# A change to a kernel

A Trainium2 kernel in Tile for eight cores. Each change is traced through the code before it is run; then its result is given, and at the end why.

## The inputs

From the reference program:

~~~python
kernel_name = 'mk_adaln_d1_jaxref_r8_d82fc0'
~~~

The reference program's inputs, by name, type and shape, before any split over the cores:

~~~text
L0_attn_x: bfloat16 [8, 1024, 128]
L0_attn_W1: bfloat16 [128, 128]
L0_attn_b1: bfloat16 [128]
L0_attn_W2: bfloat16 [128, 16]
L0_attn_b2: bfloat16 [16]
L0_attn_W3: bfloat16 [128, 16]
L0_attn_b3: bfloat16 [16]
L0_attn_Wl1: bfloat16 [128, 128]
L0_attn_bl1: bfloat16 [128]
L0_attn_Wl2: bfloat16 [128, 128]
L0_attn_bl2: bfloat16 [128]
L0_attn_Wf1: bfloat16 [256, 128]
L0_attn_bf1: bfloat16 [128]
L0_attn_Wf2: bfloat16 [128, 128]
L0_attn_bf2: bfloat16 [128]
L0_attn_state_init: bfloat16 [1, 128, 16]
L0_attn_A: bfloat16 [128, 16]
L0_ffn_W1: bfloat16 [8, 128, 512]
L0_ffn_b1: bfloat16 [8, 512]
L0_ffn_W2: bfloat16 [8, 512, 128]
L0_ffn_b2: bfloat16 [8, 128]
L0_ffn_Wr: bfloat16 [128, 8]
L0_ffn_br: bfloat16 [8]
L0_c: bfloat16 [8, 128]
L0_wmod: bfloat16 [128, 768]
~~~

## The kernel

This version passes the check below. Lines that stand in the diff are not repeated here, as marked.

~~~python
from concourse import bass, mybir
BF = mybir.dt.bfloat16
F16 = mybir.dt.float16
F32 = mybir.dt.float32
I32 = mybir.dt.int32
ACT = mybir.ActivationFunctionType
ALU = mybir.AluOpType
AX = mybir.AxisListType
ET = mybir.EngineType
NJ = 4
T = NJ * 128
# ... lines 12 to 17 stand in the diff
def run(gen):
    while True:
        try:
            next(gen)
        except StopIteration as e:
            return e.value
def weave(main, fill, ratio, skip=0):
    res = [None, None]
    alive = [True, True]
    def step(k, g):
        if alive[k]:
            try:
                next(g)
            except StopIteration as e:
                res[k], alive[k] = e.value, False
    n, acc = 0, 0.0
    while alive[0]:
        step(0, main)
        n += 1
        if n > skip:
            acc += ratio
            while acc >= 1:
                step(1, fill)
                acc -= 1
    while alive[1]:
        step(1, fill)
    return res
def kernel(tc, ins, outs):
    nc = tc.nc
    out = outs[0]
    V, S, G, PE = nc.vector, nc.scalar, nc.gpsimd, nc.tensor
    P = lambda k: ins["L0_attn_" + k]
    F = lambda k: ins["L0_ffn_" + k]
    from contextlib import ExitStack
    with ExitStack() as st:
        cp = st.enter_context(tc.sbuf_pool(name="const", bufs=1))
        wp = st.enter_context(tc.sbuf_pool(name="work", bufs=2))
# ... lines 55 to 91 stand in the diff
        b2p = cp.tile([128, 128], BF, name="b2p")
        warm = cp.tile([128, 512], F16, name="warm")
        V.memset(warm[:], 0.0)
        eps = cp.tile([128, 1], F32, name="eps")
        V.memset(eps[:], 1e-5)
        identb = cp.tile([128, 128], BF, name="identb")
        V.tensor_scalar(identb[:], io_f[:], 0.0, None, op0=ALU.is_equal)
        ident = cp.tile([128, 128], F16, name="ident")
# ... lines 100 to 106 stand in the diff
        io_j = cp.tile([128, 8], F32, name="io_j")
        G.iota(io_j[:], [[-16, 8]], base=0, channel_multiplier=1, allow_small_or_imprecise_dtypes=True)
        rev8 = cp.tile([128, 8], F32, name="rev8")
        G.iota(rev8[:], [[-1, 8]], base=8, channel_multiplier=0, allow_small_or_imprecise_dtypes=True)
        rev_p = cp.tile([128, 1], F32, name="rev_p")
        G.iota(rev_p[:], [[0, 1]], base=8, channel_multiplier=-1, allow_small_or_imprecise_dtypes=True)
        def ln_stats(src, tag):
            bs = wp.tile([128, NJ, 6], F32, name="bs" + tag, tag="bs")
            mv = wp.tile([128, NJ, 2], F32, name="mv" + tag, tag="mv")
            for j in range(NJ):
                V.bn_stats(bs[:, j, :], src[:, j, :])
            for j in range(NJ):
                V.bn_aggr(mv[:, j, :], bs[:, j, :])
            return mv
        def ln_rstd(mv, tag):
            lv = wp.tile([128, NJ], F32, name="lv" + tag, tag="lv")
            S.activation(lv[:], mv[:, :, 1], ACT.Ln, bias=eps[:])
            r = wp.tile([128, NJ], F32, name="r" + tag, tag="ln_r")
            S.activation(r[:], lv[:], ACT.Exp, scale=-0.5)
            return r
        def ln_apply(src, dst, mv, r, j):
# ... lines 128 to 179 stand in the diff
        H = cp.tile([128, 16, 8], F16, name="H")
        sgn = cp.tile([128, 16], F32, name="sgn")
        Zn = cp.tile([128, 128, 16], BF, name="Zn")
        Znf = Zn[:].rearrange("k j n -> k (j n)")
        W2rep = cp.tile([128, 128], BF, name="W2rep")
        W3rep = cp.tile([128, 128], BF, name="W3rep")
        na = cp.tile([128, 16], BF, name="na")
        def consts_z():
            a1 = cp.tile([128, 16], BF, name="a1")
            V.tensor_scalar(a1[:], A[:], -1.0, None, op0=ALU.mult)
            V.tensor_tensor(na[:], a1[:], A[:], op=ALU.min)
            for q in range(4):
                sl = slice(q * 32, q * 32 + 32)
                G.tensor_tensor(Zn[:, sl, :], identb[:, sl].unsqueeze(2).to_broadcast([128, 32, 16]),
                                na[:].unsqueeze(1).to_broadcast([128, 32, 16]), op=ALU.mult)
        def consts_w():
            G.tensor_copy(W3rep[:].rearrange("k (a n) -> k a n", a=8), W3a[:].unsqueeze(1).to_broadcast([128, 8, 16]))
            G.tensor_copy(W2rep[:].rearrange("k (a n) -> k a n", a=8), W2a[:].unsqueeze(1).to_broadcast([128, 8, 16]))
        def consts_g():
# ... lines 199 to 204 stand in the diff
            mj0 = cp.tile([128, 8], F32, name="mj0")
            V.tensor_scalar(mj0[:], io_j[:], 0.0, None, op0=ALU.is_ge)
            maskj = cp.tile([128, 8], F32, name="maskj")
            V.scalar_tensor_tensor(maskj[:], io_j[:], 15.0, mj0[:], op0=ALU.is_le, op1=ALU.mult)
            yield
            gsg = cp.tile([128, 256], F32, name="gsg")
            V.tensor_scalar(gsg[:], gps[:, 0:256], 0.0, 2.0, op0=ALU.is_ge, op1=ALU.mult)
            gab = cp.tile([128, 256], F32, name="gab")
            V.scalar_tensor_tensor(gab[:], gsg[:], -1.0, gps[:, 0:256], op0=ALU.add, op1=ALU.mult)
            V.tensor_scalar(gab[:], gab[:], 0.25, None, op0=ALU.max)
            V.scalar_tensor_tensor(gg[:], gsg[:], -1.0, gab[:], op0=ALU.add, op1=ALU.mult)
            yield
            V.tensor_tensor(diag_ga[:], ident[:], ga_bc, op=ALU.mult)
            Hm = cp.tile([128, 16, 8], F32, name="Hm")
            V.tensor_tensor(Hm[:], h0T[:].unsqueeze(2).to_broadcast([128, 16, 8]),
# ... lines 220 to 341 stand in the diff
            mv = ln_stats(x2, "b")
            yield
            r = ln_rstd(mv, "b")
            yield
# ... lines 346 to 357 stand in the diff
                          skip_group_check=True)
            yield
            lg = wp.tile([128, NJ, 8], F32, name="lg")
            V.tensor_tensor(lg[:], lp[:, 0:NJ * 8].rearrange("p (j e) -> p j e", j=NJ),
                            br[:].unsqueeze(1).to_broadcast([128, NJ, 8]), op=ALU.add)
            mx = wp.tile([128, NJ], F32, name="mx")
            V.tensor_reduce(mx[:], lg[:], axis=AX.X, op=ALU.max)
            V.tensor_tensor(lg[:], lg[:], mx[:].unsqueeze(2).to_broadcast([128, NJ, 8]), op=ALU.subtract)
            w8 = wp.tile([128, NJ, 8], F32, name="w8")
            V.scalar_tensor_tensor(w8[:], lg[:], 0.0, rev8[:].unsqueeze(1).to_broadcast([128, NJ, 8]),
# ... lines 368 to 390 stand in the diff
        def gate_of(lg):
            u = wp.tile([128, NJ, 8], F32, name="u")
            S.activation(u[:], lg[:], ACT.Tanh, scale=0.5)
            d = wp.tile([128, NJ, 8], F32, name="ud")
            V.tensor_scalar(d[:], u[:], -1.0, 1.0, op0=ALU.mult, op1=ALU.add)
            V.reciprocal(d[:], d[:])
            V.scalar_tensor_tensor(d[:], u[:], 1.0, d[:], op0=ALU.add, op1=ALU.mult)
            gate = wp.tile([128, NJ], F32, name="gate")
            V.tensor_reduce(gate[:], d[:], axis=AX.X, op=ALU.add)
            V.reciprocal(gate[:], gate[:])
# ... lines 401 to 410 stand in the diff
            zs = [pp.tile([128, T], F32, name="z", tag="z", bufs=3) for _ in range(2)]
            for h in range(2):
# ... lines 413 to 429 stand in the diff
                t = l2_tile(j, hid, oh, ohT, gate, x2, ob)
                next(t)
                if prev is not None:
                    run(prev)
                prev = t
                yield
            run(prev)
            yield
        def exchange(i, ob):
            every = cp.tile([128, 8, NJ * 128], BF, name=f"every{i}")
            with tc.collective(replica_groups=[list(range(8))], shared_outs=[every[:]], sems=1) as cc_:
                (recv,) = cc_.sems
                inc = cc_.remote_dma_broadcast_einops(every[:], ob[:].rearrange("p j d -> p (j d)"), remote_sem=recv,
                                                      repeat="R p f -> S p R f")
                cc_.wait_inc(recv, inc, acquire=[every[:]])
            for r in range(8):
                (nc.sync, nc.scalar)[r % 2].dma_start(
                    out=out[r, :, :].rearrange("(p j) d -> p j d", j=8)[:, i * NJ:(i + 1) * NJ, :],
                    in_=every[:, r, :].rearrange("p (j d) -> p j d", j=NJ))
        consts_z()
        consts_w()
        G.memset(b1p[:], 0.0)
        G.memset(b2p[:], 0.0)
        W1s = load("W1s", F("W1")[:, :, :].rearrange("e k f -> k e f"), [128, 8, 512], nc.sync)
# ... lines 454 to 503 stand in the diff
        obB = wp.tile([128, NJ, 128], BF, name="ob")
        run(l2(hidB, rtB[2], rtB[3], gateB, rtB[0], obB))
        exchange(1, obB)
~~~

## The check

Each version is built for the chip and then run in the instruction-level simulator with its race detector on. The run must end, and the outputs must be finite and agree with the reference within bounds. A version can fail by a data race, a semaphore race, a deadlock, NaN or inf, wrong values, a read of memory that it has not written, or a refusal by the build. The simulator fills memory that was never written with NaN and refuses most reads of bytes that still belong to an earlier tile. Tile gives a tile its slot at its first write; tiles of one tag take their slots in the order in which the code first writes them, while other ready work may be reordered; a deadlock over slots is found when the kernel is built.

## Change 1, to the kernel above

~~~diff
--- before.py
+++ after.py
@@ -12,6 +12,7 @@
 TH = T // 2
 POOL_PAIRS = (0, 2, 3, 5, 6)
 MASK_POOL = (5, 6, 7)
+MASK_ORDER = (5, 0, 6, 1, 2, 7, 3, 4)
 def input_shard_spec():
     m = ("core_a", "core_b", "hbm")
     return {"L0_attn_x": (m, None, None), "L0_c": (m, None)}
@@ -55,37 +56,38 @@
         pp = st.enter_context(tc.psum_pool(name="ps", bufs=1))
         st.enter_context(tc.manual_schedule(engines={ET.PE, ET.Activation, ET.DVE, ET.Pool, ET.SP}))
         def mm_tile(dt=F32, name="mm"):
-            return pp.tile([128, 512], dt, name=name, tag="mm", bufs=4)
+            return pp.tile([128, 512], dt, name=name, tag="mm", bufs=3)
         def load(name, ap, shape, eng, dt=BF):
             t = cp.tile(shape, dt, name="w_" + name)
             eng.dma_start(out=t[:], in_=ap)
             return t
+        colh = cp.tile([128, 6], BF, name="colh")
+        nc.scalar.dma_start(out=colh[:, 0:1], in_=ins["L0_c"][:, :].rearrange("o k -> k o"))
+        S.preload_act_table_set("natural_log_exp_and_others")
+        for i, k in enumerate(("bl1", "bl2", "bf1", "bf2", "b1")):
+            nc.scalar.dma_start(out=colh[:, 1 + i:2 + i], in_=P(k)[:].unsqueeze(1))
         xt_ = cp.tile([128, 8, 128], BF, name="x_in")
         xv = P("x")[0, :, :].rearrange("(p j) d -> p j d", j=8)
         nc.sync.dma_start(out=xt_[:, 0:4, :], in_=xv[:, 0:4, :])
-        rows = cp.tile([8, 128], BF, name="rows")
-        nc.scalar.dma_start(out=rows[0:1, :], in_=ins["L0_c"][:, :])
-        S.preload_act_table_set("natural_log_exp_and_others")
-        for i, k in enumerate(("bl1", "bl2", "bf1", "bf2", "b1")):
-            nc.sync.dma_start(out=rows[1 + i:2 + i, :], in_=P(k)[:].unsqueeze(0))
-        for i, k in ((6, "b2"), (7, "b3")):
+        wmod = load("wmod", ins["L0_wmod"][:, :], [128, 768], nc.sync)
+        Wl1 = load("Wl1", P("Wl1")[:, :], [128, 128], nc.sync)
+        W1a = load("W1a", P("W1")[:, :], [128, 128], nc.sync)
+        Wf2 = load("Wf2", P("Wf2")[:, :], [128, 128], nc.sync)
+        Wl2 = load("Wl2", P("Wl2")[:, :], [128, 128], nc.sync)
+        Wf1 = load("Wf1", P("Wf1")[:, :].rearrange("(a k) h -> k a h", a=2), [128, 2, 128], nc.sync)
+        nc.sync.dma_start(out=xt_[:, 4:8, :], in_=xv[:, 4:8, :])
+        io_f = cp.tile([128, 128], F32, name="io_f")
+        G.iota(io_f[:], [[1, 128]], base=0, channel_multiplier=-1, allow_small_or_imprecise_dtypes=True)
+        A = load("A", P("A")[:, :], [128, 16], nc.gpsimd)
+        Ar = load("Ar", P("A")[:, :].rearrange("(c e) n -> c (e n)", e=8), [16, 128], nc.gpsimd)
+        h0r = load("h0", P("state_init")[0, :, :].rearrange("(c e) n -> c (e n)", e=8), [16, 128], nc.gpsimd)
+        W3a = load("W3a", P("W3")[:, :], [128, 16], nc.gpsimd)
+        W2a = load("W2a", P("W2")[:, :], [128, 16], nc.gpsimd)
+        rows = cp.tile([2, 128], BF, name="rows")
+        for i, k in enumerate(("b2", "b3")):
             nc.sync.dma_start(
                 out=rows[i:i + 1, :].rearrange("o (a n) -> o a n", a=8),
                 in_=P(k)[:].unsqueeze(0).unsqueeze(0).to_broadcast([1, 8, 16]))
-        io_f = cp.tile([128, 128], F32, name="io_f")
-        G.iota(io_f[:], [[1, 128]], base=0, channel_multiplier=-1, allow_small_or_imprecise_dtypes=True)
-        wmod = load("wmod", ins["L0_wmod"][:, :], [128, 768], nc.gpsimd)
-        A = load("A", P("A")[:, :], [128, 16], nc.gpsimd)
-        Ar = load("Ar", P("A")[:, :].rearrange("(c e) n -> c (e n)", e=8), [16, 128], nc.gpsimd)
-        h0r = load("h0", P("state_init")[0, :, :].rearrange("(c e) n -> c (e n)", e=8), [16, 128], nc.gpsimd)
-        Wl1 = load("Wl1", P("Wl1")[:, :], [128, 128], nc.sync)
-        Wl2 = load("Wl2", P("Wl2")[:, :], [128, 128], nc.sync)
-        Wf1 = load("Wf1", P("Wf1")[:, :].rearrange("(a k) h -> k a h", a=2), [128, 2, 128], nc.sync)
-        Wf2 = load("Wf2", P("Wf2")[:, :], [128, 128], nc.sync)
-        W1a = load("W1a", P("W1")[:, :], [128, 128], nc.sync)
-        W3a = load("W3a", P("W3")[:, :], [128, 16], nc.sync)
-        W2a = load("W2a", P("W2")[:, :], [128, 16], nc.sync)
-        nc.sync.dma_start(out=xt_[:, 4:8, :], in_=xv[:, 4:8, :])
         Wr = load("Wr", F("Wr")[:, :], [128, 8], nc.sync)
         br = load("br", F("br")[:].unsqueeze(0).to_broadcast([128, 8]), [128, 8], nc.sync)
         b1p = cp.tile([128, 512], BF, name="b1p")
@@ -100,7 +102,7 @@
         V.tensor_scalar(ident[:], io_f[:], 0.0, None, op0=ALU.is_equal)
         eighth = cp.tile([128, 128], F16, name="eighth")
         V.memset(eighth[:], 0.125)
-        wps = mm_tile(F32, "wps")
+        wps = pp.tile([128, 512], F32, name="wps", tag="po", bufs=2)
         def heat(n):
             for _ in range(n):
                 PE.matmul(wps[:], lhsT=warm[:, 0:128], rhs=warm[:], start=True, stop=True)
@@ -128,52 +130,59 @@
             V.tensor_scalar(dst[:, j, :], src[:, j, :], mv[:, j, 0:1], r[:, j:j + 1],
                             op0=ALU.subtract, op1=ALU.mult)
         HV = [slice(0, TH), slice(TH, T)]
-        def evac(dst, ps, bias, relu, split):
-            parts = HV if split else [slice(0, T)]
-            for k, h in enumerate(parts):
+        class Ps:
+            def __init__(self, split, dt=F32):
+                self.t = [mm_tile(dt)]
+                if split:
+                    self.t.append(pp.tile([128, T], dt, name="z2", tag="z", bufs=3))
+                self.parts = HV if split else [slice(0, T)]
+            def items(self):
+                return [(k, t[:, 0:h.stop - h.start], h) for k, (t, h) in enumerate(zip(self.t, self.parts))]
+        def evac(dst, ps, bias, relu):
+            for k, t, h in ps.items():
                 if k == 1:
-                    S.activation(dst[:, h], ps[:, h], ACT.Relu if relu else ACT.Identity, bias=bias)
+                    S.activation(dst[:, h], t, ACT.Relu if relu else ACT.Identity, bias=bias)
                 elif relu:
-                    V.tensor_scalar(dst[:, h], ps[:, h], bias, 0.0, op0=ALU.add, op1=ALU.max)
+                    V.tensor_scalar(dst[:, h], t, bias, 0.0, op0=ALU.add, op1=ALU.max)
                 else:
-                    V.tensor_scalar(dst[:, h], ps[:, h], bias, None, op0=ALU.add)
-        def mm(ps, lhsT, rhs, split, start=True, stop=True):
-            for k, h in enumerate(HV if split else [slice(0, T)]):
-                PE.matmul(ps[:, h], lhsT=lhsT, rhs=rhs[:, h], start=start and k == 0, stop=stop, skip_group_check=True)
-        heat(5)
-        cps = mm_tile(BF, "cps")
-        PE.transpose(cps[:, 0:8], rows[:], identb[0:8, 0:8])
-        PE.transpose(cps[:, 16:32], Ar[:], identb[0:16, 0:16])
-        PE.transpose(cps[:, 32:48], h0r[:], identb[0:16, 0:16])
+                    V.tensor_scalar(dst[:, h], t, bias, None, op0=ALU.add)
+        def mm(ps, lhsT, rhs, start=True, stop=True):
+            for k, t, h in ps.items():
+                PE.matmul(t, lhsT=lhsT, rhs=rhs[:, h], start=start, stop=stop)
+        heat(9)
         xi0 = xt_[:, 0:NJ, :]
-        mvA = ln_stats(xi0, "a0")
-        rA = ln_rstd(mvA, "a0")
-        xnA = wp.tile([128, NJ, 128], F16, name="xnA", tag="xn")
-        for j in range(NJ):
-            ln_apply(xi0, xnA, mvA, rA, j)
         col = cp.tile([128, 8], F32, name="col")
-        V.tensor_copy(col[:], cps[:, 0:8])
-        cc, bl1, bl2, bf1, bf2, b1c, b2c, b3c = [col[:, i:i + 1] for i in range(8)]
+        V.tensor_copy(col[:, 0:1], colh[:, 0:1])
+        cc, bl1, bl2, bf1, bf2, b1r, b2c, b3c = [col[:, i:i + 1] for i in range(8)]
         ce = cp.tile([128, 1], F32, name="ce")
         V.tensor_scalar(ce[:], cc, -1.0, 80.0, op0=ALU.mult, op1=ALU.min)
         S.activation(ce[:], ce[:], ACT.Exp)
+        mvA = ln_stats(xi0, "a0")
+        rA = ln_rstd(mvA, "a0")
         S.preload_act_table_set("exp_and_others")
         V.tensor_scalar(ce[:], ce[:], 1.0, None, op0=ALU.add)
         V.reciprocal(ce[:], ce[:])
         silu = cp.tile([128, 128], F16, name="silu")
         V.tensor_tensor(silu[:], ce[:].to_broadcast([128, 128]), cc.to_broadcast([128, 128]), op=ALU.mult)
-        heat(2)
         mps = mm_tile(F32, "mps")
         for k, m in enumerate((0, 1, 3, 4)):
             PE.matmul(mps[:, k:k + 1], lhsT=wmod[:, m * 128:(m + 1) * 128], rhs=silu[:, 0:1], start=True, stop=True,
                       skip_group_check=True)
-        tpA = mm_tile(F16, "tp")
+        xnA = wp.tile([128, NJ, 128], F16, name="xnA", tag="xn")
         for j in range(NJ):
-            PE.transpose(tpA[:, j * 128:(j + 1) * 128], xnA[:, j, :], ident[:])
+            ln_apply(xi0, xnA, mvA, rA, j)
+        tpA = Ps(True, F16)
+        for j in range(NJ):
+            PE.transpose(tpA.t[j // 2][:, (j % 2) * 128:(j % 2) * 128 + 128], xnA[:, j, :], ident[:])
         modc = cp.tile([128, 2, 2], F32, name="modc")
-        V.tensor_copy(modc[:].rearrange("p a b -> p (a b)"), mps[:, 0:4])
-        V.tensor_scalar(modc[:, :, 1], modc[:, :, 1], 1.0, None, op0=ALU.add)
+        S.activation(modc[:, :, 0], mps[:, 0:4:2], ACT.Copy)
+        S.activation(modc[:, :, 1], mps[:, 1:4:2], ACT.Identity, bias=1.0)
         sa, ca1, sb, cb1 = modc[:, 0, 0:1], modc[:, 0, 1:2], modc[:, 1, 0:1], modc[:, 1, 1:2]
+        wT = mm_tile(BF, "wT")
+        PE.transpose(wT[:, 0:128], Wf2[:], identb[:])
+        Wf2T = cp.tile([128, 128], BF, name="Wf2T")
+        W21 = cp.tile([128, 128], F16, name="W21")
+        b1c = cp.tile([128, 1], F32, name="b1c")
         gg = cp.tile([128, 256], F32, name="gg")
         ga_bc, gb_bc = gg[:, 0:128], gg[:, 128:256]
         diag_ga = cp.tile([128, 128], F16, name="diag_ga")
@@ -199,6 +208,11 @@
             gps = mm_tile(F32, "gps")
             PE.matmul(gps[:, 0:128], lhsT=silu[:], rhs=wmod[:, 256:384], start=True, stop=True, skip_group_check=True)
             PE.matmul(gps[:, 128:256], lhsT=silu[:], rhs=wmod[:, 640:768], start=True, stop=True, skip_group_check=True)
+            cps = mm_tile(BF, "cps")
+            PE.transpose(cps[:, 16:32], Ar[:], identb[0:16, 0:16])
+            PE.transpose(cps[:, 32:48], h0r[:], identb[0:16, 0:16])
+            PE.transpose(cps[:, 48:50], rows[:], identb[0:2, 0:2])
+            V.tensor_copy(col[:, 6:8], cps[:, 48:50])
             V.tensor_scalar(sgn[:], cps[:, 16:32], 0.0, 4.0, op0=ALU.is_lt, op1=ALU.mult)
             h0T = cp.tile([128, 16], F32, name="h0T")
             V.tensor_copy(h0T[:], cps[:, 32:48])
@@ -220,122 +234,139 @@
                             maskj[:].unsqueeze(1).to_broadcast([128, 16, 8]), op=ALU.mult)
             V.tensor_tensor(H[:], Hm[:], ga_bc.rearrange("p (c j) -> p c j", c=16), op=ALU.mult)
             yield
-        def modulate(dst, tp, scale, bias, split):
-            for k, h in enumerate(HV if split else [slice(0, T)]):
+        def modulate(dst, tp, scale, bias):
+            for k, t, h in tp.items():
                 if k == 1:
-                    S.activation(dst[:, h], tp[:, h], ACT.Identity, bias=bias, scale=scale)
+                    S.activation(dst[:, h], t, ACT.Identity, bias=bias, scale=scale)
                 else:
-                    V.tensor_scalar(dst[:, h], tp[:, h], scale, bias, op0=ALU.mult, op1=ALU.add)
+                    V.tensor_scalar(dst[:, h], t, scale, bias, op0=ALU.mult, op1=ALU.add)
         def front(tp, split, table):
             hT = wp.tile([128, T], F16, name="hT")
-            modulate(hT, tp, ca1, sa, split)
-            yield
-            ps = mm_tile()
-            mm(ps, Wl1[:], hT, split)
-            psf = mm_tile(F32, "psf")
-            mm(psf, Wf1[:, 0, :], hT, split, True, False)
+            modulate(hT, tp, ca1, sa)
+            if split:
+                V.tensor_copy(col[:, 1:6], colh[:, 1:6])
+                S.activation(Wf2T[:], wT[:, 0:128], ACT.Copy)
+            yield
+            ps = Ps(split)
+            mm(ps, Wl1[:], hT)
+            psf = Ps(split)
+            mm(psf, Wf1[:, 0, :], hT, True, False)
             l1 = wp.tile([128, T], F16, name="l1")
-            evac(l1, ps, bl1, True, split)
-            yield
-            ps = mm_tile()
-            mm(ps, Wl2[:], l1, split)
+            evac(l1, ps, bl1, True)
+            yield
+            ps = Ps(split)
+            mm(ps, Wl2[:], l1)
             l2 = wp.tile([128, T], F16, name="l2")
             if table:
-                S.activation(l2[:], ps[:], ACT.Tanh, bias=bl2)
+                for k, t, h in ps.items():
+                    S.activation(l2[:, h], t, ACT.Tanh, bias=bl2)
                 S.preload_act_table_set("natural_log_exp_and_others")
             else:
                 yt = wp.tile([128, T], F32, name="yt")
-                V.tensor_scalar(yt[:], ps[:], bl2, 40.0, op0=ALU.add, op1=ALU.min)
+                V.tensor_scalar(yt[:], ps.t[0][:], bl2, 40.0, op0=ALU.add, op1=ALU.min)
                 yield
                 S.activation(yt[:], yt[:], ACT.Exp, scale=2.0)
-                yield
-                V.tensor_scalar(yt[:], yt[:], 1.0, None, op0=ALU.add)
-                V.reciprocal(yt[:], yt[:])
+                S.activation(yt[:], yt[:], ACT.Ln, bias=1.0)
+                yield
+                S.activation(yt[:], yt[:], ACT.Exp, scale=-1.0)
                 V.tensor_scalar(l2[:], yt[:], -2.0, 1.0, op0=ALU.mult, op1=ALU.add)
-            yield
-            for h in (HV if split else [slice(0, T)]):
-                PE.matmul(psf[:, h], lhsT=Wf1[:, 1, :], rhs=l2[:, h], start=False, stop=True, skip_group_check=True)
+            if split:
+                w21 = mm_tile(F32, "w21")
+                PE.matmul(w21[:, 0:128], lhsT=Wf2T[:], rhs=W1a[:], start=True, stop=True)
+                b21 = mm_tile(F32, "b21")
+                PE.matmul(b21[:, 0:1], lhsT=W1a[:], rhs=colh[:, 4:5], start=True, stop=True)
+                V.tensor_copy(W21[:], w21[:, 0:128])
+                V.tensor_tensor(b1c[:], b21[:, 0:1], b1r, op=ALU.add)
+            yield
+            mm(psf, Wf1[:, 1, :], l2, False, True)
             f1 = wp.tile([128, T], F16, name="f1")
-            evac(f1, psf, bf1, True, split)
-            yield
-            ps = mm_tile()
-            mm(ps, Wf2[:], f1, split)
-            xt = wp.tile([128, T], F16, name="xt")
-            evac(xt, ps, bf2, False, split)
-            yield
-            ps = mm_tile()
-            mm(ps, W1a[:], xt, split)
+            evac(f1, psf, bf1, True)
+            yield
+            ps = Ps(split)
+            mm(ps, W21[:], f1)
             yc = wp.tile([128, T], F32, name="yc")
             ex = wp.tile([128, T], F32, name="ex")
             de = wp.tile([128, T], F16, name="de")
-            parts = HV if split else [slice(0, T)]
-            for h in parts:
-                V.tensor_scalar(yc[:, h], ps[:, h], b1c, 30.0, op0=ALU.add, op1=ALU.min)
+            for k, t, h in ps.items():
+                V.tensor_scalar(yc[:, h], t, b1c[:], 30.0, op0=ALU.add, op1=ALU.min)
             if not split:
                 yield
-            for h in parts:
+            for k, t, h in ps.items():
                 S.activation(ex[:, h], yc[:, h], ACT.Exp)
-            for h in parts:
+            for k, t, h in ps.items():
                 S.activation(yc[:, h], ex[:, h], ACT.Ln, bias=1.0)
+            psx = mm_tile(F32, "psx")
+            PE.matmul(psx[:], lhsT=Wf2[:], rhs=f1[:], start=True, stop=True)
             if not split:
                 yield
-            for h in parts:
-                V.scalar_tensor_tensor(de[:, h], ps[:, h], b1c, yc[:, h], op0=ALU.add, op1=ALU.max)
-            psc = mm_tile()
-            mm(psc, W3rep[:], xt, False)
-            psb = mm_tile()
-            mm(psb, W2rep[:], xt, False)
-            Cr = wp.tile([128, T], F16, name="Cr")
+            for k, t, h in ps.items():
+                V.scalar_tensor_tensor(de[:, h], t, b1c[:], yc[:, h], op0=ALU.add, op1=ALU.max)
+            xt = wp.tile([128, T], F16, name="xt")
+            V.tensor_scalar(xt[:], psx[:], bf2, None, op0=ALU.add)
+            yield
+            return de, xt
+        def front_q(i, box):
+            de, xt = box["f"][i]
+            psc = mm_tile(F32, "psc")
+            PE.matmul(psc[:], lhsT=W3rep[:], rhs=xt[:], start=True, stop=True)
+            psb = mm_tile(F32, "psb")
+            PE.matmul(psb[:], lhsT=W2rep[:], rhs=xt[:], start=True, stop=True)
+            Cr = box["C"][i] = wp.tile([128, T], F16, name="Cr")
             V.tensor_scalar(Cr[:], psc[:], b3c, None, op0=ALU.add)
             yield
-            return de, Cr, xt, psb
-        def front_q(de, Cr, xt, psb):
+            CB = wp.tile([128, T], F16, name="CB")
+            V.scalar_tensor_tensor(CB[:], psb[:], b2c, Cr[:], op0=ALU.add, op1=ALU.mult)
+            yield
+            pcb = mm_tile(F32, "pcb")
+            PE.matmul(pcb[:], lhsT=eighth[:], rhs=CB[:], start=True, stop=True)
             q = wp.tile([128, T], F16, name="q")
             V.tensor_tensor(q[:], xt[:], de[:], op=ALU.mult)
-            CB = wp.tile([128, T], F16, name="CB")
-            V.scalar_tensor_tensor(CB[:], psb[:], b2c, Cr[:], op0=ALU.add, op1=ALU.mult)
-            yield
-            pcb = mm_tile()
-            PE.matmul(pcb[:], lhsT=eighth[:], rhs=CB[:], start=True, stop=True)
-            qc = wp.tile([128, T], F16, name="qc")
+            qc = box["q"][i] = wp.tile([128, T], F16, name="qc")
             V.tensor_tensor(qc[:], pcb[:], q[:], op=ALU.mult)
             yield
-            return qc
-        def attention(de, Cr, qc_box):
-            po = pp.tile([128, NJ, 128], F32, name="po", tag="po", bufs=1)
-            Es, gs, gcs = {}, {}, {}
-            def outs_(p):
+        def attention(box):
+            po, Es, gs, gcs = {}, {}, {}, {}
+            def outs_(q):
+                i, p = divmod(q, 8)
+                if p == 0:
+                    po[i] = pp.tile([128, NJ, 128], F32, name="po", tag="po", bufs=2)
                 for s in range(2):
                     c = p * 2 + s
                     for j in range(NJ):
-                        PE.matmul(po[:, j, c * 8:(c + 1) * 8], lhsT=gcs[p][:, s, j * 128:(j + 1) * 128],
+                        PE.matmul(po[i][:, j, c * 8:(c + 1) * 8], lhsT=gcs[q][:, s, j * 128:(j + 1) * 128],
                                   rhs=H[:, c, :], start=(c == 0 and j == 0), stop=False, skip_group_check=True)
-            for p in range(8 + 3):
-                if p < 8:
-                    E = Es[p] = wp.tile([128, 2, T], F16, name="E", bufs=3)
+                if p == 7:
+                    for j in range(NJ):
+                        PE.matmul(po[i][:, j, :], lhsT=box["q"][i][:, j * 128:(j + 1) * 128], rhs=diag_ga[:],
+                                  start=False, stop=True, skip_group_check=True)
+                    box["po"][i] = po[i]
+            for q in range(16 + 3):
+                if q < 16:
+                    i, p = divmod(q, 8)
+                    while box["f"][i] is None:
+                        yield
+                    de = box["f"][i][0]
+                    E = Es[q] = wp.tile([128, 2, T], F16, name="E", bufs=3)
                     for s in range(2):
                         c = p * 2 + s
                         z = pp.tile([128, T], F32, name="z", tag="z", bufs=3)
                         PE.matmul(z[:], lhsT=Znf[:, c * 128:(c + 1) * 128], rhs=de[:], start=True, stop=True)
                         S.activation(E[:, s, :], z[:], ACT.Exp)
-                if 1 <= p <= 8:
-                    g = gs[p - 1] = wp.tile([128, 2, T], F16, name="g", bufs=3)
-                    S.activation(g[:], Es[p - 1][:], ACT.Exp, scale=-1.0, bias=1.0)
+                yield
+                if 1 <= q <= 16:
+                    i, p = divmod(q - 1, 8)
+                    g = gs[q - 1] = wp.tile([128, 2, T], F16, name="g", bufs=3)
+                    S.activation(g[:], Es[q - 1][:], ACT.Exp, scale=-1.0, bias=1.0)
                     for s in range(2):
-                        c = (p - 1) * 2 + s
+                        c = p * 2 + s
                         V.tensor_scalar(g[:, s, :], g[:, s, :], sgn[:, c:c + 1], None, op0=ALU.min)
-                    V.tensor_tensor(g[:], g[:], Es[p - 1][:], op=ALU.max)
-                    gc = gcs[p - 1] = wp.tile([128, 2, T], F16, name="gc", bufs=4)
-                    eng = G if (p - 1) in POOL_PAIRS else V
-                    eng.tensor_tensor(gc[:], g[:], Cr[:].unsqueeze(1).to_broadcast([128, 2, T]), op=ALU.mult)
-                if p >= 3:
-                    outs_(p - 3)
-                yield
-            qc = qc_box[0]
-            for j in range(NJ):
-                PE.matmul(po[:, j, :], lhsT=qc[:, j * 128:(j + 1) * 128], rhs=diag_ga[:],
-                          start=False, stop=True, skip_group_check=True)
-            return po
+                    V.tensor_tensor(g[:], g[:], Es[q - 1][:], op=ALU.max)
+                    gc = gcs[q - 1] = wp.tile([128, 2, T], F16, name="gc", bufs=4)
+                    eng = G if p in POOL_PAIRS else V
+                    eng.tensor_tensor(gc[:], g[:], box["C"][i][:].unsqueeze(1).to_broadcast([128, 2, T]), op=ALU.mult)
+                if q >= 3:
+                    outs_(q - 3)
+                yield
         def route(i, po):
             x2 = wp.tile([128, NJ, 128], F32, name="x2")
             V.tensor_tensor(x2[:], po[:], xt_[:, i * NJ:(i + 1) * NJ, :], op=ALU.add)
@@ -346,12 +377,13 @@
             xn = wp.tile([128, NJ, 128], F16, name="xn2", tag="xn")
             for j in range(NJ):
                 ln_apply(x2, xn, mv, r, j)
-            tp = mm_tile(F16, "tp")
-            for j in range(NJ):
-                PE.transpose(tp[:, j * 128:(j + 1) * 128], xn[:, j, :], ident[:])
-            yield
+            yield
+            tp = Ps(False, F16)
+            for j in range(NJ):
+                PE.transpose(tp.t[0][:, j * 128:(j + 1) * 128], xn[:, j, :], ident[:])
             h2T = wp.tile([128, T], F16, name="h2T")
-            modulate(h2T, tp, cb1, sb, False)
+            modulate(h2T, tp, cb1, sb)
+            yield
             lp = mm_tile(F32, "lp")
             for j in range(NJ):
                 PE.matmul(lp[:, j * 8:(j + 1) * 8], lhsT=h2T[:, j * 128:(j + 1) * 128], rhs=Wr[:], start=True, stop=True,
@@ -368,23 +400,23 @@
                                    op0=ALU.is_ge, op1=ALU.mult)
             lab = wp.tile([128, NJ], F16, name="lab")
             V.tensor_reduce(lab[:], w8[:], axis=AX.X, op=ALU.max)
+            yield
             bp = mm_tile(F32, "bp")
             for j in range(NJ):
                 PE.matmul(bp[:, j * 128:(j + 1) * 128], lhsT=lab[:, j:j + 1].to_broadcast([128, 128]), rhs=ident[:],
                           start=True, stop=True, skip_group_check=True)
-            yield
             lrow = wp.tile([128, T], F16, name="lrow")
             V.tensor_copy(lrow[:], bp[:])
             hm = wp.tile([128, 8, T], F16, name="hm")
-            for e in range(8):
+            for n, e in enumerate(MASK_ORDER):
                 mk = wp.tile([128, T], F16, name="mk", bufs=4)
                 V.tensor_scalar(mk[:], lrow[:], float(8 - e), None, op0=ALU.is_equal)
                 (G if e in MASK_POOL else V).tensor_tensor(hm[:, e, :], mk[:], h2T[:], op=ALU.mult)
-                if e % 2:
+                if n % 2:
                     yield
             ohT = wp.tile([128, T], F16, name="ohT")
             V.tensor_scalar(ohT[:], lrow[:], rev_p[:], None, op0=ALU.is_equal)
-            oh = wp.tile([128, NJ, 8], F16, name="oh")
+            oh = wp.tile([128, NJ, 8], F32, name="oh")
             V.tensor_tensor(oh[:], w8[:], lab[:].unsqueeze(2).to_broadcast([128, NJ, 8]), op=ALU.is_equal)
             yield
             return x2, lg, oh, ohT, hm
@@ -401,10 +433,13 @@
             return gate
         def l1_mm(f, ohT, hm):
             lp = mm_tile(F32, "l1p")
-            for e in range(8):
+            for n, e in enumerate((0, 1, 2, 3, 4, 5, 6, 7)):
                 PE.matmul(lp[:], lhsT=W1s[:, e, :].rearrange("k (n c) -> k c n", c=4)[:, f, :], rhs=hm[:, e, :],
-                          start=(e == 0), stop=False)
+                          start=(n == 0), stop=False)
+                if n % 3 == 2:
+                    yield
             PE.matmul(lp[:], lhsT=b1p[:].rearrange("k (n c) -> k c n", c=4)[:, f, :], rhs=ohT[:], start=False, stop=True)
+            yield
             return lp
         def l2_tile(j, hid, oh, ohT, gate, x2, ob):
             zm = wp.tile([128, 8, 128], F16, name="zm", bufs=3)
@@ -413,17 +448,21 @@
                 for f in range(4):
                     PE.matmul(zs[h][:].rearrange("p (e d) -> p e d", e=4), lhsT=hid[:, f, j * 128:(j + 1) * 128],
                               rhs=W2s[:, h * 4:(h + 1) * 4, f * 128:(f + 1) * 128], start=(f == 0), stop=(f == 3))
-                V.tensor_tensor(zm[:, h * 4:(h + 1) * 4, :], zs[h][:].rearrange("p (e d) -> p e d", e=4),
-                                oh[:, j, h * 4:(h + 1) * 4].unsqueeze(2).to_broadcast([128, 4, 128]), op=ALU.mult)
-            yield
-            rp = pp.tile([128, NJ, 128], F32, name="po", tag="po", bufs=1)
+                zv = zs[h][:].rearrange("p (e d) -> p e d", e=4)
+                if h == 0:
+                    V.tensor_tensor(zm[:, 0:4, :], zv, oh[:, j, 0:4].unsqueeze(2).to_broadcast([128, 4, 128]), op=ALU.mult)
+                else:
+                    for e in range(4):
+                        S.activation(zm[:, 4 + e, :], zv[:, e, :], ACT.Copy, scale=oh[:, j, 4 + e:5 + e])
+            yield
+            rp = pp.tile([128, NJ, 128], F32, name="po", tag="po", bufs=2)
             o = rp[:, 0, :]
             PE.matmul(o, lhsT=ohT[:, j * 128:(j + 1) * 128], rhs=b2p[:], start=True, stop=False)
             for e in range(8):
                 PE.matmul(o, lhsT=ident[:], rhs=zm[:, e, :], start=False, stop=(e == 7))
             o1 = wp.tile([128, 128], F32, name="o1")
             V.scalar_tensor_tensor(o1[:], o, gate[:, j:j + 1], gb_bc, op0=ALU.mult, op1=ALU.mult)
-            V.tensor_tensor(ob[:, j, :], o1[:], x2[:, j, :], op=ALU.add)
+            G.tensor_tensor(ob[:, j, :], o1[:], x2[:, j, :], op=ALU.add)
         def l2(hid, oh, ohT, gate, x2, ob):
             prev = None
             for j in range(NJ):
@@ -454,50 +493,53 @@
         W2s = load("W2s", F("W2")[:, :, :].rearrange("e (k c) d -> k e (c d)", c=4), [128, 8, 512], nc.sync)
         nc.sync.dma_start(out=b1p[0:8, :], in_=F("b1")[:, :])
         nc.sync.dma_start(out=b2p[0:8, :], in_=F("b2")[:, :])
-        fa, _ = weave(front(tpA, True, True), consts_g(), 0.5)
-        de, Cr, xt, psb = fa
-        boxA, boxB = [None], [None]
-        def fill_a():
-            boxA[0] = yield from front_q(*fa)
-            xi = xt_[:, NJ:2 * NJ, :]
-            mv = ln_stats(xi, "a1")
-            yield
-            r = ln_rstd(mv, "a1")
-            yield
-            xn = wp.tile([128, NJ, 128], F16, name="xnB", tag="xn")
-            for j in range(NJ):
-                ln_apply(xi, xn, mv, r, j)
-            tp = mm_tile(F16, "tp")
-            for j in range(NJ):
-                PE.transpose(tp[:, j * 128:(j + 1) * 128], xn[:, j, :], ident[:])
-            yield
-            fb = yield from front(tp, False, False)
-            boxB[0] = yield from front_q(*fb)
-            return fb
-        poA, fb = weave(attention(de, Cr, boxA), fill_a(), 1.6, 1)
-        def fill_b():
-            rt = yield from route(0, poA)
+        box = {"f": [None, None], "C": [None, None], "q": [None, None], "po": [None, None]}
+        cg = consts_g()
+        fa = front(tpA, True, True)
+        for _ in range(4):
+            next(fa)
+            heat(1)
+        xiB = xt_[:, NJ:2 * NJ, :]
+        mvB = ln_stats(xiB, "a1")
+        next(fa)
+        rB = ln_rstd(mvB, "a1")
+        box["f"][0] = run(fa)
+        xnB = wp.tile([128, NJ, 128], F16, name="xnB", tag="xn")
+        for j in range(NJ):
+            ln_apply(xiB, xnB, mvB, rB, j)
+        def fill():
+            yield from front_q(0, box)
+            yield from cg
+            tp = Ps(False, F16)
+            for j in range(NJ):
+                PE.transpose(tp.t[0][:, j * 128:(j + 1) * 128], xnB[:, j, :], ident[:])
+            box["f"][1] = yield from front(tp, False, False)
+            yield from front_q(1, box)
+            while box["po"][0] is None:
+                yield
+            rt = yield from route(0, box["po"][0])
             pre = []
             for f in range(3):
-                pre.append(l1_mm(f, rt[3], rt[4]))
-                yield
+                pre.append((yield from l1_mm(f, rt[3], rt[4])))
             return rt, pre
-        poB, (rtA, preA) = weave(attention(fb[0], fb[1], boxB), fill_b(), 1.4)
-        S_r = route(1, poB)
+        _, (rtA, preA) = weave(attention(box), fill(), 1)
+        S_r = route(1, box["po"][1])
         next(S_r)
         next(S_r)
         hidA = wp.tile([128, 4, T], F16, name="hid")
         S.preload_act_table_set("gelu_and_others")
         for f in range(3):
             S.activation(hidA[:, f, :], preA[f][:], ACT.Gelu)
-        lp3 = l1_mm(3, rtA[3], rtA[4])
+        next(S_r)
+        lp3 = run(l1_mm(3, rtA[3], rtA[4]))
         S.activation(hidA[:, 3, :], lp3[:], ACT.Gelu)
+        next(S_r)
         gateA = gate_of(rtA[1])
         obA = wp.tile([128, NJ, 128], BF, name="ob")
         _, rtB = weave(l2(hidA, rtA[2], rtA[3], gateA, rtA[0], obA), S_r, 2.0)
         hidB = wp.tile([128, 4, T], F16, name="hid")
         for f in range(4):
-            lp = l1_mm(f, rtB[3], rtB[4])
+            lp = run(l1_mm(f, rtB[3], rtB[4]))
             S.activation(hidB[:, f, :], lp[:], ACT.Gelu)
         gateB = gate_of(rtB[1])
         exchange(0, obA)
~~~

### Trace

1. Hunks in diff order.
   - `MASK_ORDER` is added.
   - PSUM tags: `mm` drops from 4 bufs to 3. `wps` moves to tag `po` with 2 bufs.
   - Loads: `colh` [128,6] holds c, bl1, bl2, bf1, bf2 and b1 as columns. `rows` shrinks to [2,128] (b2, b3).
   - `Ps` splits a tile over tags `mm` and `z`. `evac`, `mm` and `modulate` walk its items.
   - Preamble: `col[:, 0:1]` comes from `colh`. `modc` moves to ScalarE. `wT`, `Wf2T`, `W21` and `b1c` are new.
   - `consts_g` now also transposes `Ar`, `h0r` and `rows`, and fills `col[:, 6:8]`.
   - `front` uses the folded weight `W21`. `front_q` takes over psc, psb and Cr.
   - `attention` covers both halves in 16+3 trips with two yields per trip.
   - `route`, `l1_mm` and `l2_tile`: yields move, `oh` becomes F32, half of `zm` goes to ScalarE, and the last add goes to GpSimd.
   - Driver: one weave of `attention(box)` with `fill()` at ratio 1.

2. PSUM space. Tag `mm` takes 3 banks, `po` 2 and `z` 3, which is 8 in all. The Trainium skill's PSUM page gives 8 banks of 2 KiB per partition. The largest tile is 512 fp32, one bank. The space closes.

3. Slots of `mm` in the first `front`. The order of first writes is mps, tpA.t[0], wT, then ps and psf, then the second ps, w21, b21. Does b21 meet a full tag? psf stays open until `evac(f1, psf, bf1, True)`. The first ps is drained by `evac(l1, ...)`, and the second by the Tanh. So w21 and b21 take those two freed slots while psf keeps its own. This closes for slots drawn from a free pool. The tag `z` goes tpA.t[1], ps, psf, ps, ps, and psf again is the only one held long.

4. Folding algebra. `W21` is `Wf2T.T @ W1a`, which is Wf2·W1a. With `lhsT=W21[:]` the product is W1a.T·Wf2.T·f1, equal to the old W1a.T·xt without its bias. The bias is `lhsT=W1a[:], rhs=colh[:, 4:5]`. Column 4 of `colh` is bf2, since column 0 is c and `1 + i` gives bl1, bl2, bf1, bf2, b1. Adding `b1r` = `col[:, 5:6]` completes it. The values agree.

5. Who writes each column of `col`? `V.tensor_copy(col[:, 0:1], colh[:, 0:1])` runs in the preamble. `V.tensor_copy(col[:, 1:6], colh[:, 1:6])` runs in the first step of the split `front`, before `evac(l1, ps, bl1, True)`. Columns 6 and 7 (`b2c`, `b3c`) have a single writer, `V.tensor_copy(col[:, 6:8], cps[:, 48:50])`, inside `consts_g`. When does `consts_g` run?

6. `cg = consts_g()` only creates a generator; no body line runs there. The driver then steps `fa` four times with `heat(1)`, once more with `next(fa)`, and finishes it by `run(fa)`. None of these touches `cg`. The only consumer is `yield from cg` in `fill`, after `yield from front_q(0, box)`. Earlier, `weave(front(...), consts_g(), 0.5)` had interleaved it with the first `front`; that line is removed.

7. The weave by hand, with ratio 1 and skip 0: each main step is followed by one fill step.
   - Main 1: `box["f"][0]` is set, so q=0 issues its two z matmuls and E, up to the middle yield.
   - Fill 1: `front_q(0, box)` issues psc and psb, then `V.tensor_scalar(Cr[:], psc[:], b3c, None, op0=ALU.add)`. It reads `col[:, 7:8]`.
   - Main 2: the rest of q=0 does nothing. Fill 2: CB reads `b2c`, `col[:, 6:7]`.
   - Main 3: q=1 issues E. Fill 3: pcb, q, qc.
   - Main 4: the second half of q=1 issues `V.tensor_scalar(g[:, s, :], g[:, s, :], sgn[:, c:c + 1], None, op0=ALU.min)`.
   - Fill 4: `front_q` ends, and `cg` starts for the first time: gps, cps, the copy to `col[:, 6:8]`, and `sgn`.

   So `b3c` is read at fill 1, `b2c` at fill 2 and `sgn` at main 4, while all three are written at fill 4.

8. Could a reordering save this? Is there a writer the readers could wait for? Dependencies follow traced order: the write at fill 4 comes after the reads, so it becomes a write-after-read, and the reads wait for no write of those bytes. On VectorE the schedule is manual, by `tc.manual_schedule(engines={... ET.DVE ...})`, so the Cr add precedes the copy in its queue, and the Trainium skill describes the VectorE queue as strict FIFO. The copy cannot overtake the add.

9. Could an unseen line write these bytes? `col` is a fresh bufs=1 constant tile, and the driver region is printed whole in the last hunk. `sgn` is written only by `V.tensor_scalar(sgn[:], cps[:, 16:32], ...)` in `consts_g`. The finding stands: the first Cr uses two-input arithmetic with a per-partition scalar never written, and `sgn` is read as a tile with no first write at all.

10. The remaining consumers of `consts_g`. `H` is written in its third step, fill 6, and first read by `outs_(0)` in the second half of q=3, main 8. That closes. `diag_ga` is read at p == 7, later still. `gb_bc` is read in `l2_tile`, far later.

11. Later slots. `pre` holds three l1p tiles in three `mm` slots. Before the next `mm` write come `next(S_r)` twice (x2 with statistics, then `ln_rstd`), which take none, and three Gelu reads that free them. The third `next(S_r)` only applies the norm. `l1_mm(3, ...)` then has room. In `attention`, gc has 4 bufs: the earlier occupant of the slot that trip q writes, `gcs[q-5]`, was read by `outs_(q-5)` in trip q-2. Closed.

12. New operands. `G.tensor_tensor(ob[:, j, :], o1[:], x2[:, j, :], op=ALU.add)` reads only SBUF tiles, which GpSimd may. The ScalarE scale `oh[:, j, 4 + e:5 + e]` is a [128,1] fp32 column. The masks come in `MASK_ORDER`, a permutation of 0..7, and `hm[:, e, :]` is indexed by e, so every slot is filled.

13. Weighing. The read of `b3c` in `col[:, 7:8]` at fill 1, followed by `b2c` and `sgn`, precedes the only writes on every schedule. The consequence is either a refusal of the unwritten read or NaN carried through Cr; a read of never-written memory comes first. Nothing else found competes. The forecast is a failure by reading unwritten bytes.

Verdict before the run: it reads memory that it has not written, or goes out of bounds (chance of passing: 4 in 100).

### Result

The version read memory that it had not written, or went out of bounds.

~~~text
concourse.bass_interp.WorkerFailure: Worker process crashed during simulation: 1 (exit code 1), 2 (exit code 1), 3 (exit code 1), 4 (exit code 1), 5 (exit code 1), 6 (exit code 1), 7 (exit code 1), 8 (exit code 1)
Worker 1 raised RuntimeError: Attempt to read data for sbuf tensor col_175 (id: 33) accessed memory that's uninitialized
(The other workers' errors are in this exception's `raised`, and on stderr.)
~~~

## Trying a fix

Trace steps 5 to 9 found this fault: `col_175` is the tile `col`, whose column 7, `b3c`, `front_q` reads before `consts_g` starts. A repair has to trace the writes of `col[:, 6:8]` and `sgn` before the weave, without delaying `box["C"][0]`, which main 4 needs.

~~~diff
--- before.py
+++ after.py
@@ -508,4 +508,6 @@
         for j in range(NJ):
             ln_apply(xiB, xnB, mvB, rB, j)
+        next(cg)
+        next(cg)
         def fill():
             yield from front_q(0, box)
~~~

Two steps of `cg` before the weave write `col[:, 6:8]` and `sgn`, and read `gps` out, so all three `mm` slots are free for `front_q`. The third step writes `H` at fill 4, before main 8. `box["C"][0]` still comes at fill 1, and `box["f"][1]` at fill 14, before main 17. The remaining risk is a later fault that the first one hid, such as the new ScalarE operands. Chance of passing: 80 in 100.

The patched version passed the check.

The run confirms that the writes of `col[:, 6:8]` and `sgn` now precede their first reads, and that nothing else fails the check; the patched version was not run on a chip. The patch cures the fault. The try is too strict in "before the weave": a `next(cg)` inside `fill`, ahead of `front_q` and with no yield between them, would also be traced before the first read and would leave `box["C"][0]` at fill 1 (by the code, not run). The second `next(cg)` adds more order than those reads need: it puts the `gsg`, `gab` and `gg` work ahead of the weave. A need for the second is not shown.

## Why change 1 failed

The deciding rule comes from the code: a generator's body runs only when it is stepped, and a write traced later cannot supply an earlier read. Before change 1, `V.tensor_copy(col[:], cps[:, 0:8])` stood in the preamble, and `weave(front(tpA, True, True), consts_g(), 0.5)` drained `consts_g` before attention. A chip would be harmed (not run): by the code, Cr, CB and the `sgn` clamp would use whatever those bytes held.

The trace in hindsight. The forecast was right, by the real cause. Step 7 decided it, and steps 6 and 8 support it.

Step 3 errs in "psf again is the only one held long": the `ps` made for `W21` is read for `yc` and again by the final `scalar_tensor_tensor` for `de`, so it stays live across the Exp and Ln. This does not touch the fault.

Step 9 overstates in "never written" and "no first write at all": column 7 of `col` and `sgn` are written at fill 4, as step 7 says, only after their first reads. Step 13 repeats it with "never-written memory". Step 9 also errs in calling the driver region "printed whole in the last hunk": its first lines, from `consts_z()`, and its last, from `obB`, stand in the kernel listing. Neither part writes `col` or `sgn`.

The `sgn` read of step 7 is an unwritten read of a second tensor, which the message does not name; in the patched version the first `next(cg)` writes it too. The pass also leaves the slot and fold checks of steps 3, 4 and 11 uncontradicted in the simulator, though the patch changes the slot timing of `gps` and `cps`.

To carry over. When a change moves writes into a generator, or steps a generator later than before, find the step at which each of its writes is emitted and compare it with the first read, including reads through column aliases such as `b3c`.
